# A change to a kernel

A Trainium2 kernel in raw Bass. Each change is traced through the code before it is run; then its result is given, and at the end why.

## The inputs

From the reference program:

~~~python
kernel_name = 'mk_rec_standalone_d1_rec_r8_ec5f32'
_drawn_inputs = setup_inputs
def setup_inputs(seed: int=0):
    np.random.seed(seed)
    _w = jnp.asarray
    def _rec_inputs():
        import jax
        import jax.numpy as jnp
        _rk = jax.random.key(seed)
        r_x0 = jax.random.bernoulli(jax.random.fold_in(_rk, 1), 1e-05, (1024, 12500)).astype(jnp.float32)
        r_x1 = jax.random.bernoulli(jax.random.fold_in(_rk, 2), 2e-05, (1024, 6250)).astype(jnp.float32)
        r_x2 = jax.random.bernoulli(jax.random.fold_in(_rk, 3), 5e-05, (1024, 2500)).astype(jnp.float32)
        r_x3 = jax.random.bernoulli(jax.random.fold_in(_rk, 4), 0.0001, (1024, 1250)).astype(jnp.float32)
        r_x4 = jax.random.bernoulli(jax.random.fold_in(_rk, 5), 0.0002, (1024, 625)).astype(jnp.float32)
        r_x5 = jax.random.bernoulli(jax.random.fold_in(_rk, 6), 0.0005, (1024, 250)).astype(jnp.float32)
        r_x6 = jax.random.bernoulli(jax.random.fold_in(_rk, 7), 0.001, (1024, 1000)).astype(jnp.float32)
        r_x7 = jax.random.bernoulli(jax.random.fold_in(_rk, 8), 0.002, (1024, 500)).astype(jnp.float32)
        r_x8 = jax.random.bernoulli(jax.random.fold_in(_rk, 9), 0.005, (1024, 200)).astype(jnp.float32)
        r_x9 = jax.random.bernoulli(jax.random.fold_in(_rk, 10), 0.01, (1024, 100)).astype(jnp.float32)
        return (r_x0, r_x1, r_x2, r_x3, r_x4, r_x5, r_x6, r_x7, r_x8, r_x9)
    r_x0, r_x1, r_x2, r_x3, r_x4, r_x5, r_x6, r_x7, r_x8, r_x9 = _rec_inputs()
    def _L0_rec_setup():
        import jax, jax.numpy as jnp
        import numpy as np
        VOCABS = [12500, 6250, 2500, 1250, 625, 250, 1000, 500, 200, 100]
        BATCH = 1024
        EMB_DIM = 64
        key = jax.random.key(seed)
        inp = {}
        for i, v in enumerate(VOCABS):
            key, k_idx, k_w = jax.random.split(key, 3)
            idx = jax.random.randint(k_idx, (BATCH,), 0, v)
            inp[f'x{i}'] = jax.nn.one_hot(idx, v, dtype=jnp.float32)
            inp[f'w{i}'] = jax.random.normal(k_w, (v, EMB_DIM), dtype=jnp.float32) * 0.05
        return inp
    _L0_rec_all = _L0_rec_setup()
    _L0_rec_in = {k: v for k, v in _L0_rec_all.items() if k in ('w0', 'w1', 'w2', 'w3', 'w4', 'w5', 'w6', 'w7', 'w8', 'w9')}
    del _L0_rec_all
    return {'r_x0': r_x0, 'r_x1': r_x1, 'r_x2': r_x2, 'r_x3': r_x3, 'r_x4': r_x4, 'r_x5': r_x5, 'r_x6': r_x6, 'r_x7': r_x7, 'r_x8': r_x8, 'r_x9': r_x9, 'L0_rec_w0': _L0_rec_in['w0'], 'L0_rec_w1': _L0_rec_in['w1'], 'L0_rec_w2': _L0_rec_in['w2'], 'L0_rec_w3': _L0_rec_in['w3'], 'L0_rec_w4': _L0_rec_in['w4'], 'L0_rec_w5': _L0_rec_in['w5'], 'L0_rec_w6': _L0_rec_in['w6'], 'L0_rec_w7': _L0_rec_in['w7'], 'L0_rec_w8': _L0_rec_in['w8'], 'L0_rec_w9': _L0_rec_in['w9']}
def setup_inputs(seed=0):
    import zlib
    import numpy as np
    out = dict(_drawn_inputs(seed))
    spreads = {}
    factors = {}
    for name, (base, spread) in spreads.items():
        noise = np.random.default_rng([zlib.crc32(name.encode()), seed]).standard_normal(out[name].shape)
        drawn = base * np.exp(spread * noise) if base else spread * noise
        out[name] = jnp.asarray(drawn.astype(out[name].dtype))
    for name, factor in factors.items():
        out[name] = (out[name] * factor).astype(out[name].dtype)
    return out
~~~

## The kernel

This version passes the check below. Lines that stand in the diff are not repeated here, as marked.

~~~python
from contextlib import ExitStack
import concourse.bass as bass
from concourse import mybir
# ... lines 4 to 10 stand in the diff
P = 128
# ... lines 12 to 44 stand in the diff
        self.slot, self.turn = k % SLOTS, k // SLOTS
        self.tail = tile + n == TILES[table]
# ... lines 47 to 55 stand in the diff
            at += n
        for chunk in self.chunks:
            chunk.group = self
# ... lines 59 to 77 stand in the diff
    x_tail = [x[P * (n - 1):P * (n - 1) + rows] for n, rows, x in zip(TILES, TAIL, xs)]
    w_dram = [w.rearrange("(p t) d -> p (t d)", p=P) for w in ws]
    with ExitStack() as ctx:
        def sb(name, shape, dt):
            return ctx.enter_context(nc.sbuf_tensor(name, shape, dt))
        def sem(name):
# ... lines 84 to 124 stand in the diff
        flag_ready = sem("flag_ready")
        stored = sem("stored")
        gx_landed = sem("gx_landed")
        gw_landed = sem("gw_landed")
        gx_ready = sem("gx_ready")
        g_multiplied = sem("g_multiplied")
        g_added = sem("g_added")
# ... lines 132 to 166 stand in the diff
                at = chunk.tile * BATCH
                sp.dma_start(x_of(chunk),
# ... lines 169 to 186 stand in the diff
            odd = sp.value_load(odd_flag[0:1, 0:1], min_val=0, max_val=FLAG_MAX)
            sp.wait_ge(stored, 16 * (NT + 1))
            with sp.If(odd != 0):
                for t in range(NT):
                    base = sum(TILES[:t])
                    def load_tile(i, rows, x):
                        sp.wait_ge(g_multiplied, base + i + 1)
                        sp.dma_start(in_slot(0, BATCH)[0:rows], x).then_inc(gx_landed, 16)
                        sp.dma_start(g_weights[:, 0, :], w_dram[t][:, bass.ds(i * D, D)]
                                     ).then_inc(gw_landed, 16)
                    if TILES[t] > 1:
                        with sp.Fori(0, TILES[t] - 1) as i:
# ... lines 199 to 214 stand in the diff
                    act.wait_ge(x_multiplied, chunk.k - SETS + 1)
                nc.scalar.activation(
# ... lines 217 to 318 stand in the diff
                for t in range(NT):
                    base = sum(TILES[:t])
                    def multiply_tile(i, rows):
                        pe.wait_ge(gx_landed, 16 * (base + i + 1))
                        pe.wait_ge(gw_landed, 16 * (base + i + 1))
                        pe.wait_ge(gx_ready, 2 * (base + i + 1))
                        for b in range(NB):
                            block_b = slice(b * P, (b + 1) * P)
                            nc.tensor.matmul(sums[:, b, 0:D], in_slot(0, BATCH)[0:rows, block_b],
                                             g_weights[0:rows, 0, :], start=True, stop=True,
                                             skip_group_check=True)
                            last = nc.tensor.matmul(sums[:, b, D:2 * D],
                                                    in_slot(1, BATCH)[0:rows, block_b],
                                                    g_weights[0:rows, 1, :], start=False, stop=True,
                                                    skip_group_check=True)
                        last.then_inc(g_multiplied, 1)
                    if TILES[t] > 1:
                        with pe.Fori(0, TILES[t] - 1) as i:
                            multiply_tile(i, P)
                    multiply_tile(TILES[t] - 1, TAIL[t])
# ... lines 339 to 347 stand in the diff
                    dve.wait_ge(ones_counted, chunk.k - 1)
                nc.vector.tensor_scalar(
# ... lines 350 to 400 stand in the diff
            odd = dve.value_load(odd_flag[0:1, 0:1], min_val=0, max_val=FLAG_MAX)
            with dve.If(odd != 0):
                steps = [0]
                def g_link(ins):
# ... lines 405 to 419 stand in the diff
                        dve.wait_ge(gw_landed, 16 * (base + i + 1))
                        x, w = in_slot(0, BATCH)[0:rows], g_weights[:, 0, :]
                        nc.vector.tensor_tensor(in_slot(1, BATCH)[0:rows], x, x, ALU.mult
                                                ).then_inc(gx_ready, 1)
# ... lines 424 to 438 stand in the diff
    import concourse.bacc as _bacc
    from concourse.bass_utils import run_bass_kernel_spmd as _run
    nc = _bacc.Bacc("TRN2", target_bir_lowering=False, num_devices=1)
    arrays, xs, ws = {}, [], []
    for i, (tiles, rows) in enumerate(zip(TILES, TAIL)):
        x, w = _np.asarray(inputs[f"r_x{i}"]), _np.asarray(inputs[f"L0_rec_w{i}"])
        full = P * (tiles - 1)
        x = _np.pad(x.T, ((0, full + rows - VOCABS[i]), (0, 0)))
        w = _np.pad(w, ((0, full + P - VOCABS[i]), (0, 0)))
        w = _np.concatenate([w[:full].reshape(P, tiles - 1, D), w[full:].reshape(P, 1, D)], 1)
        for name, a, aps in ((f"in_x{i}_dram", x, xs), (f"in_w{i}_dram", w.reshape(P * tiles, D), ws)):
            a = _np.ascontiguousarray(a)
            arrays[name] = a
            aps.append(nc.dram_tensor(name, a.shape, F32, kind="ExternalInput").ap())
    out = nc.dram_tensor("out_0_dram", (NT + 1, P, NB, D), F32, kind="ExternalOutput").ap()
    rec_kernel(nc, xs, ws, out)
    r = _run(nc, [arrays], core_ids=[0])
    got = r.results[0]["out_0_dram"]
    return _np.ascontiguousarray(got.transpose(2, 1, 0, 3).reshape(BATCH, (NT + 1) * D))
~~~

## The check

Each version is built for the chip and then run in the instruction-level simulator with its race detector on. The run must end, and the outputs must be finite and agree with the reference within bounds. A version can fail by a data race, a semaphore race, a deadlock, NaN or inf, wrong values, a read of memory that it has not written, or a refusal by the build. The simulator fills memory that was never written with NaN and refuses most reads of bytes that still belong to an earlier tile. The race detector takes semaphore waits and drains, with what follows from them, as order. Queue order serves between TensorE's matmuls and transposes, except in the row-tile case below; on another engine it does not order a compute instruction's write after an earlier compute instruction's read, whatever the distance. It also counts as data races, when nothing orders them, two engines on one PSUM bank and 32-partition quadrant, reads included; two matmuls from different row tiles of one tiling mode into one bank and quadrant; and two Pool instructions in which different Q7 cores both read or both write the same 16 partitions, the cores being counted from each operand's start partition. A wait on an engine's compute instruction covers its earlier compute instructions. Most reads of SBUF or PSUM bytes last written under another tensor's name are refused, padding included.

## Change 1, to the kernel above

~~~diff
--- before.py
+++ after.py
@@ -4,7 +4,7 @@
 ALU = mybir.AluOpType
 ACT = mybir.ActivationFunctionType
 F32 = mybir.dt.float32
-BF16 = mybir.dt.bfloat16
+F32R = mybir.dt.float32r
 U32 = mybir.dt.uint32
 U8 = mybir.dt.uint8
 I32 = mybir.dt.int32
@@ -12,33 +12,34 @@
 D = 64
 BATCH = 1024
 NB = BATCH // P
-PARTS = 6
-PD = PARTS * D
+HALF = BATCH // 2
 VOCABS = [12500, 6250, 2500, 1250, 625, 250, 1000, 500, 200, 100]
 NT = len(VOCABS)
 TILES = [-(-v // P) for v in VOCABS]
 TAIL = [-(-(v - P * (tiles - 1)) // 16) * 16 for v, tiles in zip(VOCABS, TILES)]
 FULL = [2, 2, 2, 2]
-ROUNDS = [
-    [(8, [[1, 1]]), (6, [[2, 2, 2, 1, 1]]), (4, [[2, 2, 1]]), (9, [[1]]), (5, [[1, 1]])],
-    [(3, [[2, 2, 2], [2, 1, 1]])],
-    [(2, [FULL, [2, 2, 2], [2, 2, 1, 1]])],
-    [(1, [FULL] * 6 + [[1]])],
-    [(0, [FULL] * 12 + [[1, 1]])],
-    [(7, [[2, 1, 1]])],
+ORDER = [
+    (8, [[1, 1]]),
+    (9, [[1]]),
+    (5, [[1, 1]]),
+    (4, [[2, 2, 1]]),
+    (7, [[2, 1, 1]]),
+    (3, [[2, 2, 2], [2, 1, 1]]),
+    (2, [FULL, [2, 2, 2], [2, 2, 1, 1]]),
+    (1, [FULL] * 6 + [[1]]),
+    (0, [FULL] * 12 + [[1, 1]]),
+    (6, [[2, 2, 2, 1, 1]]),
 ]
-LAST_ROUND = len(ROUNDS) - 1
-ORDER = [t for one in ROUNDS for t, _ in one]
-LAST = ORDER[-1]
-FIRSTS = len(ROUNDS[0])
-Q_PLACE = FIRSTS + 1
-PLACE = {t: n + 1 + (n >= FIRSTS) for n, t in enumerate(ORDER)}
+LAST = ORDER[-1][0]
 CHUNK = max(FULL)
 GROUP = sum(FULL)
 SLOTS = 8
-BUFFERS = 4
-LEAD = 2
-SETS = 6
+SETS = 5
+WHOLES = 3
+PAIRS = 4
+AHEAD = 3
+COPY_AFTER, TURN_AFTER, ADD_AFTER = 2, 3, 5
+PROBE = 1.0 + 2.0 ** -20
 class Chunk:
     def __init__(self, k, table, tile, n, at):
         self.k, self.table, self.tile, self.n, self.at = k, table, tile, n, at
@@ -47,9 +48,9 @@
         self.rows = TAIL[table] if self.tail else P
         self.group = None
 class Group:
-    def __init__(self, g, round_, table, tile, sizes, k):
-        self.g, self.round, self.table, self.tile = g, round_, table, tile
-        self.tiles, self.buffer, self.turn = sum(sizes), g % BUFFERS, g // BUFFERS
+    def __init__(self, g, place, table, tile, sizes, k):
+        self.g, self.place, self.table, self.tile = g, place, table, tile
+        self.tiles, self.whole, self.turn, self.pair = sum(sizes), g % WHOLES, g // WHOLES, g % PAIRS
         self.chunks, at = [], 0
         for n in sizes:
             self.chunks.append(Chunk(k + len(self.chunks), table, tile + at, n, at))
@@ -59,19 +60,21 @@
         self.end = k + len(sizes)
 def plan():
     groups, k = [], 0
-    for n, one in enumerate(ROUNDS):
-        for table, lists in one:
-            tile = 0
-            for sizes in lists:
-                groups.append(Group(len(groups), n, table, tile, sizes, k))
-                k, tile = groups[-1].end, tile + sum(sizes)
-            assert tile == TILES[table] and lists[-1][-1] == 1
+    for n, (table, lists) in enumerate(ORDER):
+        tile = 0
+        for sizes in lists:
+            groups.append(Group(len(groups), n, table, tile, sizes, k))
+            k, tile = groups[-1].end, tile + sum(sizes)
+        assert tile == TILES[table] and lists[-1][-1] == 1
     return groups
 GROUPS = plan()
 CHUNKS = [chunk for group in GROUPS for chunk in group.chunks]
 NGROUPS, NCHUNKS = len(GROUPS), len(CHUNKS)
-BEGINS = [min(c.k for g in GROUPS if g.round == n for c in g.chunks) for n in range(len(ROUNDS))] + [NCHUNKS]
+BEGIN = [min(g.chunks[0].k for g in GROUPS if g.place == n) for n in range(NT)]
+END = [max(g.end for g in GROUPS if g.place == n) for n in range(NT)]
 FLAG_MAX = P * NCHUNKS * CHUNK * BATCH
+def due(k, after):
+    return [n for n in range(NT - 1) if min(END[n] - 1 + after, NCHUNKS - 1) == k]
 def rec_kernel(nc, xs, ws, out):
     x_dram = [x[0:P * (n - 1)].rearrange("(p t) b -> p (t b)", p=P) if n > 1 else None
               for n, x in zip(TILES, xs)]
@@ -84,41 +87,41 @@
             return ctx.enter_context(nc.semaphore(name))
         sums = ctx.enter_context(nc.psum_tensor("sums", [P, NB, 512], F32))
         x_ring = sb("x_ring", [P, SLOTS * CHUNK * BATCH], F32)
-        pieces = [sb(f"pieces{i}", [P, 3, 2, GROUP, D], F32) for i in range(BUFFERS)]
+        is_set = [sb(f"is_set{i}", [P, CHUNK * BATCH], F32R) for i in range(SETS)]
         is_one = [sb(f"is_one{i}", [P, CHUNK * BATCH], U8) for i in range(2)]
-        is_set = [sb(f"is_set{i}", [P, CHUNK * BATCH], BF16) for i in range(SETS)]
         one_counts = sb("one_counts", [P, NCHUNKS], F32)
         set_counts = sb("set_counts", [P, NCHUNKS], F32)
-        odd_counts = sb("odd_counts", [P, NCHUNKS], F32)
+        odd_counts = sb("odd_counts", [P, NCHUNKS + 1], F32)
         odd_total = sb("odd_total", [P, 1], F32)
         odd_flag = sb("odd_flag", [1, 1], I32)
-        ones = sb("ones", [P, 1], F32)
-        stages = [sb(f"stage{i}", [P, NB, PD], F32) for i in range(2)]
-        low_sum = sb("low_sum", [P, NB, D], F32)
-        q_low = sb("q_low", [P, NB, D], F32)
-        q_round = sb("q_round", [P, NB, D], F32)
-        emb_sum = sb("emb_sum", [P, NB, D], F32)
-        results = sb("results", [P, NT + 2, NB, D], F32)
-        q_total = results[:, Q_PLACE, :, :]
+        ones = sb("ones", [P, P], F32)
+        identity = sb("identity", [P, P], F32)
+        probe = sb("probe", [P, 1], F32)
+        probe_high = sb("probe_high", [P, 1], F32R)
+        whole = [sb(f"whole{i}", [P, 2, GROUP, D], F32) for i in range(WHOLES)]
+        high = [sb(f"high{i}", [P, 2, GROUP, D], F32R) for i in range(PAIRS)]
+        low = [sb(f"low{i}", [P, 2, GROUP, D], F32R) for i in range(PAIRS)]
+        turned = [sb(f"turned{i}", [P, BATCH], F32) for i in range(2)]
+        total = sb("total", [P, NB, 2, D], F32)
+        results = sb("results", [P, NT + 1, NB, D], F32)
         g_weights = sb("g_weights", [P, 2, D], F32)
-        w_landed = [sem(f"w_landed{i}") for i in range(BUFFERS)]
+        w_landed = [sem(f"w_landed{i}") for i in range(WHOLES)]
         x_landed = [sem(f"x_landed{s}") for s in range(SLOTS)]
         x_multiplied = sem("x_multiplied")
         ones_counted = sem("ones_counted")
         set_counted = sem("set_counted")
         squared = sem("squared")
-        rest_ready = sem("rest_ready")
-        pieces_ready = sem("pieces_ready")
+        high_ready = sem("high_ready")
+        probe_ready = sem("probe_ready")
+        parts_ready = sem("parts_ready")
         constants = sem("constants")
-        bank_summed = sem("bank_summed")
-        bank_copied = sem("bank_copied")
-        combined = sem("combined")
-        q_combined = sem("q_combined")
+        unit_ready = sem("unit_ready")
+        sums_copied = sem("sums_copied")
+        sums_turned = sem("sums_turned")
+        emb_copied = sem("emb_copied")
         added = sem("added")
-        q_added = sem("q_added")
-        half_read = sem("half_read")
+        squared_sum = sem("squared_sum")
         fm_ready = sem("fm_ready")
-        last_emb = sem("last_emb")
         odd_compared = sem("odd_compared")
         odd_ready = sem("odd_ready")
         odd_summed = sem("odd_summed")
@@ -132,35 +135,20 @@
         g_chain = sem("g_chain")
         g_done = sem("g_done")
         block = ctx.enter_context(nc.Block())
-        lower, upper = slice(0, NB // 2), slice(NB // 2, NB)
         def in_slot(slot, elements):
             at = slot * CHUNK * BATCH
             return x_ring[:, at:at + elements]
         def x_of(chunk):
             return in_slot(chunk.slot, chunk.n * BATCH)[0:chunk.rows]
-        def piece(group, kind):
-            return pieces[group.buffer][:, kind, :, 0:group.tiles, :]
-        def piece_upper(group, kind):
-            return pieces[group.buffer][:, kind].bitcast(BF16).rearrange(
-                "p m t (d h) -> p m t d h", h=2)[:, :, 0:group.tiles, :, 1]
-        def tile_parts(chunk, t):
-            return pieces[chunk.group.buffer][0:chunk.rows, :, :, chunk.at + t].bitcast(BF16).rearrange(
-                "p k m (d h) -> p k m d h", h=2)[:, :, :, :, 1]
-        def wait_bank(eng, n, b):
-            if b < NB - 1:
-                eng.wait_ge(bank_summed, (NB - 1) * n + b + 1)
-            else:
-                eng.wait_ge(x_multiplied, BEGINS[n + 1])
+        def summing(n, half):
+            return 2 * (n % 2) + half
+        def turning(n):
+            at = 4 + 2 * (n % 2)
+            return sums[:, at:at + 2, :].rearrange("p a (b m d) -> p (a b) m d", m=2, d=D)
+        halves = (slice(0, NB // 2), slice(NB // 2, NB))
         @block.sync
         def _(sp):
-            def load_w(group):
-                if group.g >= BUFFERS:
-                    sp.wait_ge(x_multiplied, GROUPS[group.g - BUFFERS].end)
-                at = group.tile * D
-                sp.dma_start(pieces[group.buffer][:, 0, 0, 0:group.tiles, :],
-                             w_dram[group.table][:, at:at + group.tiles * D]
-                             ).then_inc(w_landed[group.buffer], 16)
-            def load_x(chunk):
+            for chunk in CHUNKS:
                 if chunk.k >= SLOTS:
                     sp.wait_ge(ones_counted, chunk.k - SLOTS + 1)
                     sp.wait_ge(set_counted, chunk.k - SLOTS + 1)
@@ -169,18 +157,9 @@
                              x_tail[chunk.table] if chunk.tail else
                              x_dram[chunk.table][:, at:at + chunk.n * BATCH]
                              ).then_inc(x_landed[chunk.slot], 16)
-            load_w(GROUPS[0])
-            for group in GROUPS:
-                for chunk in group.chunks:
-                    load_x(chunk)
-                    if chunk.at == 0:
-                        for ahead in range(1 if not group.g else LEAD, LEAD + 1):
-                            if group.g + ahead < NGROUPS:
-                                load_w(GROUPS[group.g + ahead])
-            for n, one in enumerate(ROUNDS[:-1]):
-                sp.wait_ge(added, n + 1)
-                for t, _ in one:
-                    sp.dma_start(out[t + 1], results[:, PLACE[t], :, :]).then_inc(stored, 16)
+            for n, (t, _) in enumerate(ORDER[:-1]):
+                sp.wait_ge(emb_copied, n + 1)
+                sp.dma_start(out[t + 1], results[:, t + 1, :, :]).then_inc(stored, 16)
             sp.wait_ge(fm_ready, 1)
             sp.dma_start(out[0], results[:, 0, :, :]).then_inc(stored, 16)
             sp.wait_ge(flag_ready, 1)
@@ -199,16 +178,22 @@
                             load_tile(i, P, x_dram[t][:, bass.ds(i * BATCH, BATCH)])
                     load_tile(TILES[t] - 1, TAIL[t], x_tail[t])
                 sp.wait_ge(g_done, 1)
-                sp.dma_start(out[0], results[:, 0, :, :]).then_inc(stored, 16)
-                for t in range(NT):
-                    sp.dma_start(out[t + 1], results[:, PLACE[t], :, :]).then_inc(stored, 16)
+                for n in range(NT + 1):
+                    sp.dma_start(out[n], results[:, n, :, :]).then_inc(stored, 16)
                 sp.wait_ge(stored, 2 * 16 * (NT + 1))
         @block.scalar
         def _(act):
+            def load_w(group):
+                if group.g >= WHOLES:
+                    act.wait_ge(parts_ready, group.g - WHOLES + 1)
+                at = group.tile * D
+                act.dma_start(whole[group.whole][:, 0, 0:group.tiles, :],
+                              w_dram[group.table][:, at:at + group.tiles * D]
+                              ).then_inc(w_landed[group.whole], 16)
             def square(group):
-                act.wait_ge(w_landed[group.buffer], 16 * (group.turn + 1))
-                whole = pieces[group.buffer][:, 0, :, 0:group.tiles, :]
-                nc.scalar.activation(whole[:, 1], whole[:, 0], ACT.Square).then_inc(squared, 1)
+                act.wait_ge(w_landed[group.whole], 16 * (group.turn + 1))
+                w = whole[group.whole][:, :, 0:group.tiles, :]
+                nc.scalar.activation(w[:, 1], w[:, 0], ACT.Square).then_inc(squared, 1)
             def count_set(chunk):
                 act.wait_ge(x_landed[chunk.slot], 16 * (chunk.turn + 1))
                 if chunk.k >= SETS:
@@ -217,102 +202,109 @@
                     is_set[chunk.k % SETS][0:chunk.rows, 0:chunk.n * BATCH],
                     x_of(chunk).bitcast(U32), ACT.Sign,
                     accum_out=set_counts[0:chunk.rows, chunk.k:chunk.k + 1]).then_inc(set_counted, 1)
-            def copy_out(n):
-                if n >= 3:
-                    act.wait_ge(added, n - 1)
-                    act.wait_ge(q_added, n - 2)
-                for b in range(NB):
-                    wait_bank(act, n, b)
-                    if n == 0:
-                        bank = sums[:, b, 0:(FIRSTS + 1) * D].rearrange("p (r d) -> p r d", d=D)
-                        nc.scalar.activation(results[:, 1:Q_PLACE + 1, b, :], bank, ACT.Copy
-                                             ).then_inc(bank_copied, 1)
-                    else:
-                        nc.scalar.activation(stages[n % 2][:, b, :], sums[:, b, 0:PD], ACT.Copy
-                                             ).then_inc(bank_copied, 1)
-            act.wait_ge(constants, 3)
-            for group in GROUPS[:LEAD]:
+            def copy_sums(n):
+                act.wait_ge(x_multiplied, END[n])
+                if n >= 2:
+                    act.wait_ge(sums_turned, n - 1)
+                at = summing(n, 0)
+                nc.scalar.activation(turned[n % 2][:, :].rearrange("p (a b) -> p a b", a=2),
+                                     sums[:, at:at + 2, :], ACT.Copy).then_inc(sums_copied, 1)
+            def copy_emb(n, t):
+                act.wait_ge(sums_turned, n + 1)
+                nc.scalar.activation(results[:, t + 1, :, :], turning(n)[:, :, 0, :], ACT.Copy
+                                     ).then_inc(emb_copied, 1)
+            for group in GROUPS[:AHEAD]:
+                load_w(group)
+            act.wait_ge(constants, 4)
+            for group in GROUPS[:AHEAD - 1]:
                 square(group)
             for group in GROUPS:
                 for c, chunk in enumerate(group.chunks):
                     count_set(chunk)
-                    if c == min(2, len(group.chunks) - 1) and group.g + LEAD < NGROUPS:
-                        square(GROUPS[group.g + LEAD])
-                    if chunk.k in BEGINS[1:-1]:
-                        copy_out(BEGINS.index(chunk.k) - 1)
-            for step, banks in enumerate((lower, upper)):
-                act.wait_ge(half_read, step + 1)
-                nc.scalar.activation(results[:, PLACE[LAST], banks, :], sums[:, banks, 0:D], ACT.Copy
-                                     ).then_inc(last_emb, 1)
-            act.wait_ge(last_emb, 2)
-            act.dma_start(out[LAST + 1], results[:, PLACE[LAST], :, :]).then_inc(stored, 16)
+                    if c == min(1, len(group.chunks) - 1):
+                        if group.g + AHEAD < NGROUPS:
+                            load_w(GROUPS[group.g + AHEAD])
+                    if c == min(2, len(group.chunks) - 1) and group.g + AHEAD - 1 < NGROUPS:
+                        square(GROUPS[group.g + AHEAD - 1])
+                    for n in due(chunk.k, COPY_AFTER):
+                        copy_sums(n)
+                    for n in due(chunk.k, ADD_AFTER):
+                        copy_emb(n, ORDER[n][0])
+            n = NT - 1
+            act.wait_ge(x_multiplied, END[n])
+            act.wait_ge(sums_turned, n - 1)
+            for half in range(2):
+                nc.scalar.activation(turned[n % 2][:, half * HALF:(half + 1) * HALF],
+                                     sums[:, summing(n, half), :], ACT.Copy).then_inc(sums_copied, 1)
+            for half, blocks in enumerate(halves):
+                act.wait_ge(sums_turned, n + half + 1)
+                nc.scalar.activation(results[:, LAST + 1, blocks, :], turning(n)[:, blocks, 0, :],
+                                     ACT.Copy).then_inc(emb_copied, 1)
+            act.wait_ge(emb_copied, NT + 1)
+            act.dma_start(out[LAST + 1], results[:, LAST + 1, :, :]).then_inc(stored, 16)
             act.wait_ge(odd_summed, 1)
-            nc.scalar.activation(odd_flag[0:1, 0:1], sums[0:1, NB - 1, 0:1], ACT.Copy
+            nc.scalar.activation(odd_flag[0:1, 0:1], sums[0:1, summing(NT - 2, 0), 0:1], ACT.Copy
                                  ).then_inc(flag_ready, 1)
         @block.gpsimd
         def _(pool):
-            def split(group):
-                pool.wait_ge(squared, group.g + 1)
-                nc.gpsimd.tensor_tensor(piece(group, 1), piece(group, 0), piece_upper(group, 0),
-                                        ALU.subtract).then_inc(rest_ready, 1)
-                pool.wait_ge(rest_ready, group.g + 1)
-                nc.gpsimd.tensor_tensor(piece(group, 2), piece(group, 1), piece_upper(group, 1),
-                                        ALU.subtract).then_inc(pieces_ready, 1)
-            def add_squares(n):
-                stage = stages[n % 2]
-                pool.wait_ge(bank_copied, NB * (n + 1))
-                nc.gpsimd.tensor_tensor(q_low[:, :, :], stage[:, :, 3 * D:4 * D],
-                                        stage[:, :, 5 * D:], ALU.add).then_inc(q_combined, 1)
-                pool.wait_ge(q_combined, 2 * n - 1)
-                nc.gpsimd.tensor_tensor(q_round[:, :, :], q_low[:, :, :], stage[:, :, D:2 * D],
-                                        ALU.add).then_inc(q_combined, 1)
-                pool.wait_ge(q_combined, 2 * n)
-                nc.gpsimd.tensor_tensor(q_total, q_total, q_round[:, :, :], ALU.add
-                                        ).then_inc(q_added, 1)
-                pool.wait_ge(q_added, n)
-            begun = {g.round: g.g for g in reversed(GROUPS)}
+            pool.wait_ge(constants, 4)
+            nc.gpsimd.affine_select(identity[:, :], ones[:, :], [[-1, P]], ALU.is_equal, 0.0, base=0,
+                                    channel_multiplier=1).then_inc(unit_ready, 1)
+            nc.gpsimd.tensor_copy(probe_high[:, :], probe[:, :]).then_inc(probe_ready, 1)
             for group in GROUPS:
-                split(group)
-                for n in range(1, LAST_ROUND):
-                    if group.g == min(begun[n + 1] + LEAD, NGROUPS - 1):
-                        add_squares(n)
+                g, tiles = group.g, slice(0, group.tiles)
+                w, upper = whole[group.whole][:, :, tiles, :], high[group.pair][:, :, tiles, :]
+                pool.wait_ge(squared, g + 1)
+                if g >= PAIRS:
+                    pool.wait_ge(x_multiplied, GROUPS[g - PAIRS].end)
+                nc.gpsimd.tensor_copy(upper, w).then_inc(high_ready, 1)
+                pool.wait_ge(high_ready, g + 1)
+                nc.gpsimd.tensor_tensor(low[group.pair][:, :, tiles, :], w, upper.bitcast(F32),
+                                        ALU.subtract).then_inc(parts_ready, 1)
         @block.tensor
         def _(pe):
-            places = {t: (i, len(one)) for n, one in enumerate(ROUNDS) for i, (t, _) in enumerate(one)
-                      if n in (0, LAST_ROUND)}
-            def products(chunk, b, t, first):
-                at = t * BATCH + b * P
-                x = is_set[chunk.k % SETS][0:chunk.rows, at:at + P]
-                parts = tile_parts(chunk, t)
-                if chunk.table not in places:
-                    return nc.tensor.matmul(sums[:, b, 0:PD], x, parts, start=first, stop=False,
-                                            skip_group_check=True)
-                at, q_at = places[chunk.table]
-                columns = sums[:, b, :].rearrange("p (r d) -> p r d", d=D)
-                for kind in (2, 1, 0):
-                    last = nc.tensor.matmul(columns[:, at:q_at + 1:q_at - at, :], x, parts[:, kind],
-                                            start=first and kind == 2, stop=False,
-                                            skip_group_check=True)
-                return last
-            pe.wait_ge(constants, 3)
+            def multiply(chunk):
+                group, n = chunk.group, chunk.group.place
+                pe.wait_ge(set_counted, chunk.k + 1)
+                if chunk.k == BEGIN[n] and n >= 2:
+                    pe.wait_ge(sums_copied, n - 1)
+                x = is_set[chunk.k % SETS]
+                for t in range(chunk.n):
+                    for part in (low, high):
+                        w = part[group.pair][0:chunk.rows, :, chunk.at + t, :]
+                        first = chunk.k == BEGIN[n] and t == 0 and part is low
+                        for half in range(2):
+                            at = t * BATCH + half * HALF
+                            last = nc.tensor.matmul(sums[:, summing(n, half), :], w,
+                                                    x[0:chunk.rows, at:at + HALF], start=first,
+                                                    stop=False, skip_group_check=True)
+                last.then_inc(x_multiplied, 1)
+            def turn(n, blocks):
+                for b in range(blocks.start, blocks.stop):
+                    last = nc.tensor.transpose(turning(n)[:, b, :, :],
+                                               turned[n % 2][:, b * P:(b + 1) * P], identity[:, :])
+                last.then_inc(sums_turned, 1)
+            pe.wait_ge(constants, 4)
+            pe.wait_ge(unit_ready, 1)
             for group in GROUPS:
-                pe.wait_ge(pieces_ready, group.g + 1)
-                n = group.round
+                pe.wait_ge(parts_ready, group.g + 1)
                 for chunk in group.chunks:
-                    pe.wait_ge(set_counted, chunk.k + 1)
-                    first = chunk.k == BEGINS[n]
-                    for b in range(NB):
-                        if first and n:
-                            pe.wait_ge(bank_copied, NB * (n - 1) + b + 1)
-                        for t in range(chunk.n):
-                            last = products(chunk, b, t, first and t == 0)
-                        if chunk.k == BEGINS[n + 1] - 1 and b < NB - 1:
-                            last.then_inc(bank_summed, 1)
-                    last.then_inc(x_multiplied, 1)
-            pe.wait_ge(last_emb, 2)
+                    multiply(chunk)
+                    for n in due(chunk.k, TURN_AFTER):
+                        pe.wait_ge(sums_copied, n + 1)
+                        if n >= 2:
+                            pe.wait_ge(emb_copied, n - 1)
+                            pe.wait_ge(added, n - 1)
+                        turn(n, slice(0, NB))
+            n = NT - 1
+            pe.wait_ge(emb_copied, n - 1)
+            pe.wait_ge(added, n - 1)
+            for half, blocks in enumerate(halves):
+                pe.wait_ge(sums_copied, n + half + 1)
+                turn(n, blocks)
             pe.wait_ge(odd_ready, 1)
-            nc.tensor.matmul(sums[0:1, NB - 1, 0:1], odd_total[:, :], ones[:, :], start=True,
-                             stop=True, skip_group_check=True).then_inc(odd_summed, 1)
+            nc.tensor.matmul(sums[0:1, summing(NT - 2, 0), 0:1], odd_total[:, :], ones[:, 0:1],
+                             start=True, stop=True, skip_group_check=True).then_inc(odd_summed, 1)
             pe.wait_ge(flag_ready, 1)
             odd = pe.value_load(odd_flag[0:1, 0:1], min_val=0, max_val=FLAG_MAX)
             with pe.If(odd != 0):
@@ -339,9 +331,10 @@
         @block.vector
         def _(dve):
             nc.vector.memset(ones[:, :], 1.0).then_inc(constants, 1)
+            nc.vector.memset(probe[:, :], PROBE).then_inc(constants, 1)
             nc.vector.memset(one_counts[:, :], 0.0).then_inc(constants, 1)
             nc.vector.memset(set_counts[:, :], 0.0).then_inc(constants, 1)
-            dve.wait_ge(constants, 3)
+            dve.wait_ge(constants, 4)
             def count_ones(chunk):
                 dve.wait_ge(x_landed[chunk.slot], 16 * (chunk.turn + 1))
                 if chunk.k >= 2:
@@ -350,51 +343,39 @@
                     is_one[chunk.k % 2][0:chunk.rows, 0:chunk.n * BATCH], x_of(chunk), 1.0, None,
                     ALU.is_equal, ALU.add,
                     accum_out=one_counts[0:chunk.rows, chunk.k:chunk.k + 1]).then_inc(ones_counted, 1)
-            def combine(n):
-                dve.wait_ge(bank_copied, NB * (n + 1))
-                if n == 0:
-                    nc.vector.tensor_reduce(
-                        emb_sum[:, :, :],
-                        results[:, 1:FIRSTS + 1, :, :].rearrange("p t b d -> p b d t"),
-                        mybir.AxisListType.X, ALU.add).then_inc(added, 1)
+            def add(n):
+                dve.wait_ge(sums_turned, n + 1)
+                if not n:
+                    nc.vector.tensor_copy(total[:, :, :, :], turning(n)).then_inc(added, 1)
                     return
-                emb, stage = results[:, PLACE[ROUNDS[n][0][0]], :, :], stages[n % 2]
-                nc.vector.tensor_tensor(low_sum[:, :, :], stage[:, :, 2 * D:3 * D],
-                                        stage[:, :, 4 * D:5 * D], ALU.add).then_inc(combined, 1)
-                dve.wait_ge(combined, 2 * n - 1)
-                nc.vector.tensor_tensor(emb, low_sum[:, :, :], stage[:, :, 0:D], ALU.add
-                                        ).then_inc(combined, 1)
-                dve.wait_ge(combined, 2 * n)
-                nc.vector.tensor_tensor(emb_sum[:, :, :], emb_sum[:, :, :], emb, ALU.add
+                dve.wait_ge(added, n)
+                nc.vector.tensor_tensor(total[:, :, :, :], turning(n), total[:, :, :, :], ALU.add
                                         ).then_inc(added, 1)
-            combine_at = {min(BEGINS[n + 1] + SLOTS, NCHUNKS - 1): [] for n in range(LAST_ROUND)}
-            for n in range(LAST_ROUND):
-                combine_at[min(BEGINS[n + 1] + SLOTS, NCHUNKS - 1)].append(n)
             for chunk in CHUNKS:
                 count_ones(chunk)
-                for n in combine_at.get(chunk.k, []):
-                    combine(n)
+                for n in due(chunk.k, ADD_AFTER):
+                    add(n)
             dve.wait_ge(ones_counted, NCHUNKS)
             dve.wait_ge(set_counted, NCHUNKS)
-            nc.vector.tensor_tensor(odd_counts[:, :], set_counts[:, :], one_counts[:, :], ALU.subtract
-                                    ).then_inc(odd_compared, 1)
-            dve.wait_ge(odd_compared, 1)
+            nc.vector.tensor_tensor(odd_counts[:, 0:NCHUNKS], set_counts[:, :], one_counts[:, :],
+                                    ALU.subtract).then_inc(odd_compared, 1)
+            dve.wait_ge(probe_ready, 1)
+            nc.vector.tensor_scalar(odd_counts[:, NCHUNKS:], probe_high[:, :].bitcast(F32), 1.0, None,
+                                    ALU.not_equal).then_inc(odd_compared, 1)
+            dve.wait_ge(odd_compared, 2)
             nc.vector.tensor_reduce(odd_total[:, :], odd_counts[:, :], mybir.AxisListType.X,
                                     ALU.add).then_inc(odd_ready, 1)
-            dve.wait_ge(added, LAST_ROUND)
-            dve.wait_ge(q_added, LAST_ROUND - 1)
-            for banks in (lower, upper):
-                wait_bank(dve, LAST_ROUND, banks.stop - 1)
-                nc.vector.tensor_tensor(emb_sum[:, banks, :], sums[:, banks, 0:D],
-                                        emb_sum[:, banks, :], ALU.add)
-                nc.vector.tensor_tensor(q_total[:, banks, :], sums[:, banks, D:2 * D],
-                                        q_total[:, banks, :], ALU.add).then_inc(half_read, 1)
-            dve.wait_ge(half_read, 2)
-            fm = results[:, 0, :, :]
-            nc.vector.scalar_tensor_tensor(out=fm, in0=emb_sum[:, :, :], scalar=0.5,
-                                           in1=emb_sum[:, :, :], op0=ALU.mult, op1=ALU.mult
-                                           ).then_inc(combined, 1)
-            dve.wait_ge(combined, 2 * (LAST_ROUND - 1) + 1)
+            n = NT - 1
+            emb_sum, q_total, fm = total[:, :, 0, :], total[:, :, 1, :], results[:, 0, :, :]
+            dve.wait_ge(added, n)
+            for half, blocks in enumerate(halves):
+                dve.wait_ge(sums_turned, n + half + 1)
+                nc.vector.tensor_tensor(total[:, blocks, :, :], turning(n)[:, blocks, :, :],
+                                        total[:, blocks, :, :], ALU.add).then_inc(added, 1)
+            dve.wait_ge(added, NT + 1)
+            nc.vector.scalar_tensor_tensor(out=fm, in0=emb_sum, scalar=0.5, in1=emb_sum, op0=ALU.mult,
+                                           op1=ALU.mult).then_inc(squared_sum, 1)
+            dve.wait_ge(squared_sum, 1)
             nc.vector.scalar_tensor_tensor(out=fm, in0=q_total, scalar=-0.5, in1=fm,
                                            op0=ALU.mult, op1=ALU.add).then_inc(fm_ready, 1)
             dve.wait_ge(flag_ready, 1)
@@ -405,15 +386,13 @@
                     ins.then_inc(g_chain, 1)
                     steps[0] += 1
                     dve.wait_ge(g_chain, steps[0])
-                q = q_total
                 dve.wait_ge(stored, 16 * (NT + 1))
                 dve.wait_ge(x_multiplied, NCHUNKS)
                 nc.vector.nop().then_inc(g_multiplied, 1)
-                g_link(nc.vector.memset(q, 0.0))
-                g_link(nc.vector.memset(emb_sum[:, :, :], 0.0))
+                g_link(nc.vector.memset(total[:, :, :, :], 0.0))
                 for t in range(NT):
                     base = sum(TILES[:t])
-                    emb = results[:, PLACE[t], :, :]
+                    emb = results[:, t + 1, :, :]
                     g_link(nc.vector.memset(emb, 0.0))
                     def add_tile(i, rows):
                         dve.wait_ge(gx_landed, 16 * (base + i + 1))
@@ -424,15 +403,16 @@
                         nc.vector.tensor_tensor(g_weights[:, 1, :], w, w, ALU.mult).then_inc(gx_ready, 1)
                         dve.wait_ge(g_multiplied, base + i + 2)
                         nc.vector.tensor_tensor(emb, emb, sums[:, :, 0:D], ALU.add)
-                        nc.vector.tensor_tensor(q, q, sums[:, :, D:2 * D], ALU.add).then_inc(g_added, 1)
+                        nc.vector.tensor_tensor(q_total, q_total, sums[:, :, D:2 * D], ALU.add
+                                                ).then_inc(g_added, 1)
                         dve.wait_ge(g_added, base + i + 1)
                     if TILES[t] > 1:
                         with dve.Fori(0, TILES[t] - 1) as i:
                             add_tile(i, P)
                     add_tile(TILES[t] - 1, TAIL[t])
-                    g_link(nc.vector.tensor_tensor(emb_sum[:, :, :], emb_sum[:, :, :], emb, ALU.add))
-                g_link(nc.vector.tensor_tensor(fm, emb_sum[:, :, :], emb_sum[:, :, :], ALU.mult))
-                g_link(nc.vector.tensor_tensor(fm, fm, q, ALU.subtract))
+                    g_link(nc.vector.tensor_tensor(emb_sum, emb_sum, emb, ALU.add))
+                g_link(nc.vector.tensor_tensor(fm, emb_sum, emb_sum, ALU.mult))
+                g_link(nc.vector.tensor_tensor(fm, fm, q_total, ALU.subtract))
                 nc.vector.tensor_scalar(fm, fm, 0.5, None, ALU.mult).then_inc(g_done, 1)
 def kernel(**inputs):
     import numpy as _np
~~~

### Trace

1. The hunks, in order.
 - Constants: BF16 gives way to F32R. `ROUNDS` becomes a flat `ORDER` of ten tables. `SETS` is 5, with `WHOLES` 3, `PAIRS` 4, `AHEAD` 3, and `PROBE`.
 - `Chunk`/`Group`/`plan`: `place` replaces `round`; `BEGIN`, `END` and `due` appear.
 - Buffers: `is_set` becomes F32R; `whole`, `high`, `low`, `turned`, `total`, `identity`, `probe` and `probe_high` are new, with semaphores `sums_copied`, `sums_turned`, `emb_copied`, `parts_ready`.
 - Helpers: `summing` names banks 0-3, `turning` banks 4-7.
 - Sync: x loads and stores, with no weight loads outside the general path.
 - Scalar: weight loads, `copy_sums`, `copy_emb`, final halves.
 - Pool: identity, probe, high/low split.
 - Tensor: weights are stationary, x is moving; then transposes.
 - Vector: `add`, probe check, final halves. The general path uses `total`.

2. Plan by hand. Chunks per place are 2, 1, 2, 3, 3, 6, 11, 25, 50, 5, total 108. `END` is 2, 3, 5, 8, 11, 17, 28, 53, 103, 108. Tile sums agree with `TILES`: 12*8+2 = 98 and 6*8+1 = 49. The assertion holds.

3. Does SBUF fit? `x_ring` 65536, `is_set` 5*8192 = 40960, `is_one` 4096, `whole` 12288, `high` and `low` 32768, `turned` 8192, `total` 4096, `results` 22528, small ones about 3 KB. That is about 193.5 KB against roughly 208 KiB usable. It fits.

4. Weight buffers. `load_w` for g >= 3 waits `parts_ready` g-2, which is Pool's last read of group g-3. That split waited on `squared`, so the Square is covered too. `high`/`low` reuse waits `x_multiplied, GROUPS[g - PAIRS].end`. Group 4 waits for group 0's matmuls. For padding, `w_dram` loads all 128 partitions, so every byte split has been written. Closed.

5. Can Scalar and Pool block each other? In group g, `load_w(g+3)` needs split g, which needs `square(g)`, issued in group g-2 or the prologue, and matmuls of group g-4, whose chunks were all counted already. No cycle.

6. Matmul shapes. The stationary operand is `[rows, 2, 64]`, M = 128; the moving operand is 512 columns; the output is one full 2 KiB bank. Low is issued first with `start=first`, once per half bank, so each bank is cleared once per place. Both operands are F32R and written as F32R. The sum `low + high` rebuilds the weight to within rounding. Values look sound.

7. Summing banks. Place 2 begins at chunk 3 and waits `sums_copied` 1. `copy_sums(0)` is issued after `count_set(3)` and waits `x_multiplied` 2. PE waits on set 4 first, which Scalar has counted. Place 3, chunk 5, needs `sums_copied` 2 from the copy after chunk 4. Place 9, chunk 103, needs 8, from `copy_sums(7)` after chunk 54. No deadlock here.

8. Turning. `turn(0)` follows chunk 4, `turn(1)` chunk 5, `turn(2)` chunk 7. `turn(2)` waits `emb_copied` 1 and `added` 1, both issued after chunk 6 and needing only `sums_turned` 1. `copy_sums(2)` at chunk 6 waits `sums_turned` 1, met after chunk 4. For place 8: copy at 104, turn at 105, add and emb at 107. All progress.

9. Final halves. `sums_copied` runs to 9 and then 10, 11; PE waits 10, 11. `sums_turned` runs to 9 and then 10, 11; Scalar and Vector wait 10, 11. `added` ends at 11 = NT+1, and so does `emb_copied`. Counts agree. While Scalar copies bank 3, PE transposes into bank 6, a separate bank. Half 1's transposes go to bank 7 while half 0 is read in bank 6. PE against readers is closed.

10. Do the two readers of the turning banks meet? Scalar reads them: `act.wait_ge(sums_turned, n + 1)` and then `activation(results[:, t + 1, :, :], turning(n)[:, :, 0, :], ...)`. Vector reads them: `dve.wait_ge(sums_turned, n + 1)` and then `tensor_copy(total[:, :, :, :], turning(n))`. For n = 0 both touch banks 4 and 5 on all 128 partitions. The different columns m = 0 and m = 1 share each bank, and Vector takes both anyway.

11. Is there an indirect order between them? `emb_copied` is waited on by sync, PE and Scalar; Vector never waits on it before `add(0)`. `added` is waited on by PE and Vector; Scalar never waits on it. Through PE, `turn(2)` needs both `emb_copied` 1 and `added` 1, but that orders both reads only before later work. Before `copy_emb(0)`, Scalar's waits are `constants`, `x_landed`, `x_multiplied`, `w_landed`, `parts_ready` and `sums_turned`. None can follow `add(0)`, since PE's first wait on `added` stands at `turn(2)`, after chunk 7. x loads wait `ones_counted`, but at chunk 6 that is at most a load into a fresh slot. Conversely, Vector at chunk 6 waits `x_landed` and `ones_counted`, neither following `copy_emb(0)`. Nothing orders the pair.

12. The same holds later. For n = 7, both read banks 6 and 7 after `sums_turned` 8. The final halves read bank 6 after `sums_turned` 10 and bank 7 after 11 on both engines. The removed code had Scalar wait on `half_read`, incremented by Vector after its bank reads; that wait went with the block and has no successor. The Trainium skill's PSUM page says a ScalarE read and a VectorE read of one bank and quadrant at once raise `PSUM_COLLISION`, reads against reads included. The check counts the pair whenever it is unordered.

13. Remaining places. The probe count waits `odd_compared` 2 before the reduce. The odd total uses bank 0, whose last Scalar read is `copy_sums(8)`, covered by PE's wait for `sums_copied` 9. The transpose output is `[P, 2, D]` against a 128-column input. The element count agrees, and whether the builder insists on equal rank is not visible. `turning` merges a and b with steps 512 and 128, which is uniform. Vector ops take one PSUM input each, and Pool touches none.

14. Weighing. Counts, space, reuse and progress close. The unordered Scalar/Vector reads of banks 4 and 5 in place 0 stand on every schedule, and they repeat in every place. A build objection to F32R or the transpose shape is only possible. The forecast is a data race in the form of a PSUM bank conflict.

Verdict before the run: it fails with a data race (chance of passing: 6 in 100).

### Result

The version was refused by the build.

~~~text
AssertionError: matmul: the stationary operand (lhsT) lowers to [[1024, 128], [512, 2], [1, 64]], which must be a [K, M] pattern with exactly one free dimension (got 3 dims including the partition dim); slice or rearrange lhsT so its free dims merge (the compiler back end: "RHS AP can only have one free dimension")
  line 434, in kernel: rec_kernel(nc, xs, ws, out)
  line 264, in rec_kernel: @block.tensor
  line 292, in _: multiply(chunk)
  line 278, in multiply: last = nc.tensor.matmul(sums[:, summing(n, half), :], w,
~~~

## Trying a fix

The build refuses `w` in `multiply`: `part[group.pair][0:chunk.rows, :, chunk.at + t, :]`. `high` and `low` are `[P, 2, GROUP, D]`, so one tile's weights and squares lie GROUP * D = 512 elements apart, and a partition spans 1024: exactly `[[1024, 128], [512, 2], [1, 64]]`. Making the weights stationary set it off. The repair can place both 64-column runs together; `[P, GROUP, 2 * D]` does so without copies or further matmuls, with Pool writing through a permuted view. Other printed matmuls and transposes use flat stationary slices. Steps 10 to 12 also stand: Scalar and Vector read `turning(n)` unordered. Scalar can wait for `added` n + 1, finally n + half + 1, which Vector raises after reading the same banks.

~~~diff
--- before.py
+++ after.py
@@ -100,6 +100,6 @@
         probe_high = sb("probe_high", [P, 1], F32R)
         whole = [sb(f"whole{i}", [P, 2, GROUP, D], F32) for i in range(WHOLES)]
-        high = [sb(f"high{i}", [P, 2, GROUP, D], F32R) for i in range(PAIRS)]
-        low = [sb(f"low{i}", [P, 2, GROUP, D], F32R) for i in range(PAIRS)]
+        high = [sb(f"high{i}", [P, GROUP, 2 * D], F32R) for i in range(PAIRS)]
+        low = [sb(f"low{i}", [P, GROUP, 2 * D], F32R) for i in range(PAIRS)]
         turned = [sb(f"turned{i}", [P, BATCH], F32) for i in range(2)]
         total = sb("total", [P, NB, 2, D], F32)
@@ -212,4 +212,5 @@
             def copy_emb(n, t):
                 act.wait_ge(sums_turned, n + 1)
+                act.wait_ge(added, n + 1)
                 nc.scalar.activation(results[:, t + 1, :, :], turning(n)[:, :, 0, :], ACT.Copy
                                      ).then_inc(emb_copied, 1)
@@ -239,4 +240,5 @@
             for half, blocks in enumerate(halves):
                 act.wait_ge(sums_turned, n + half + 1)
+                act.wait_ge(added, n + half + 1)
                 nc.scalar.activation(results[:, LAST + 1, blocks, :], turning(n)[:, blocks, 0, :],
                                      ACT.Copy).then_inc(emb_copied, 1)
@@ -254,5 +256,7 @@
             for group in GROUPS:
                 g, tiles = group.g, slice(0, group.tiles)
-                w, upper = whole[group.whole][:, :, tiles, :], high[group.pair][:, :, tiles, :]
+                w = whole[group.whole][:, :, tiles, :]
+                upper, rest = (part[group.pair][:, tiles, :].rearrange("p t (m d) -> p m t d", m=2)
+                               for part in (high, low))
                 pool.wait_ge(squared, g + 1)
                 if g >= PAIRS:
@@ -260,5 +264,5 @@
                 nc.gpsimd.tensor_copy(upper, w).then_inc(high_ready, 1)
                 pool.wait_ge(high_ready, g + 1)
-                nc.gpsimd.tensor_tensor(low[group.pair][:, :, tiles, :], w, upper.bitcast(F32),
+                nc.gpsimd.tensor_tensor(rest, w, upper.bitcast(F32),
                                         ALU.subtract).then_inc(parts_ready, 1)
         @block.tensor
@@ -272,5 +276,5 @@
                 for t in range(chunk.n):
                     for part in (low, high):
-                        w = part[group.pair][0:chunk.rows, :, chunk.at + t, :]
+                        w = part[group.pair][0:chunk.rows, chunk.at + t, :]
                         first = chunk.k == BEGIN[n] and t == 0 and part is low
                         for half in range(2):
~~~

Each stationary slice now has one run of 128 elements, and the buffers keep their size. Scalar's new waits need `add(n)` at the same chunk index, whose loads and transposes depend only on earlier Scalar work, so no cycle forms; the last halves raise `added` to 10 and 11 as waited. Left are the transpose's three-dimensional output, the F32R casts on Pool, and a rule of the build not visible here. These outweigh little of the argument but were never run. Chance of passing: 66 in 100.

The patched version passed the check.

The run confirms that the build takes the new stationary slices, the transpose's output shape and the F32R writes, and that outputs and waits hold in the simulator; it was not run on a chip. The layout cures the refusal and keeps the change whole. The `added` waits put Scalar's read of `turning(n)` after Vector's, hold Scalar's later work until Vector has got that far, and imply the `sums_turned` waits kept beside them. No run tested these waits alone.

## Why change 1 failed

The deciding rule comes from the message: the stationary operand must be a [K, M] pattern with one free dimension. Two free dims, each of count above 1, merge only where the outer step equals the inner count times its step. Before the change the weights were the moving operand and flat slices of `is_set` the stationary one, so the limit never touched the weight layout.

On a chip. The build refuses this version, so no program exists and nothing reaches a chip.

The trace in hindsight. Step 6 missed the fault. It read "The stationary operand is `[rows, 2, 64]`, M = 128" and closed on "Values look sound", counting elements without writing the steps. The counts and the values were right; the layout of the stationary operand was not checked. The removed code did pass multi-dimensional slices (`parts`, `parts[:, kind]`), but as the moving operand, with `is_set` stationary.

Step 14 gave the build only a "possible" objection, to F32R or the transpose shape, and placed neither on lhsT. The patched version keeps both and was built.

The race of steps 10 to 12 was never reported by a run, since the refusal came first. The argument rests on the printed code, where nothing orders the two reads. The patched version orders them with waits on `added`, and its pass does not show what the check would have said without these.

To carry over. When a change makes a sliced multi-dimensional buffer the stationary operand of a matmul, write out its [step, count] pairs and check that the free dims merge into one. A slice that was accepted as the moving operand does not show this.
